# A change to a kernel

A Trainium2 kernel in Tile. Each change is traced through the code before it is run; then its result is given, and at the end why.

## The inputs

From the reference program:

~~~python
kernel_name = 'mk_prb_d1_jaxref_r8_0d6f52'
_drawn_inputs = setup_inputs
def setup_inputs(seed: int=0):
    np.random.seed(seed)
    _w = jnp.asarray
    def _L0_attn_setup():
        import jax, jax.numpy as jnp
        import numpy as np
        DIM_IN, DIM_K, DIM_V, N_QUERY = (128, 128, 128, 8)
        def _kaiming_uniform(key, shape):
            fan_in = shape[-2] if len(shape) > 1 else shape[-1]
            gain = 1.0 / np.sqrt(3.0)
            bound = gain * np.sqrt(3.0 / fan_in)
            return jax.random.uniform(key, shape, jnp.float32, -bound, bound)
        key = jax.random.key(seed)
        kx, kq, kk, kv, ko = jax.random.split(key, 5)
        x = jax.random.normal(kx, (4, 256, DIM_IN), dtype=jnp.float32)
        proj_q = _kaiming_uniform(kq, (N_QUERY, DIM_IN, DIM_K))
        proj_k = _kaiming_uniform(kk, (DIM_IN, DIM_K))
        proj_v = _kaiming_uniform(kv, (DIM_IN, DIM_V))
        proj_o = _kaiming_uniform(ko, (N_QUERY, DIM_IN, DIM_V))
        return {'x': x, 'proj_q': proj_q, 'proj_k': proj_k, 'proj_v': proj_v, 'proj_o': proj_o}
    _L0_attn_in = _L0_attn_setup()
    def _L0_ffn_setup():
        import jax, jax.numpy as jnp
        import numpy as np
        A, M, H = (4, 128, 128)
        E, N = (8, 512)
        key = jax.random.key(seed)
        kx, k1, k2 = jax.random.split(key, 3)
        x = jax.random.normal(kx, (A, M, H), dtype=jnp.float32)
        w1 = jax.random.normal(k1, (E, H, N), dtype=jnp.float32) * 0.02
        w2 = jax.random.normal(k2, (E, N, H), dtype=jnp.float32) * 0.02
        return {'x': x, 'w1': w1, 'w2': w2}
    _L0_ffn_in = _L0_ffn_setup()
    _d = {'L0_attn_x': _L0_attn_in['x'], 'L0_attn_proj_q': _L0_attn_in['proj_q'], 'L0_attn_proj_k': _L0_attn_in['proj_k'], 'L0_attn_proj_v': _L0_attn_in['proj_v'], 'L0_attn_proj_o': _L0_attn_in['proj_o'], 'L0_ffn_w1': _L0_ffn_in['w1'], 'L0_ffn_w2': _L0_ffn_in['w2']}
    _x0 = _d['L0_attn_x']
    _d['L0_attn_x'] = jax.random.normal(jax.random.fold_in(jax.random.key(seed), 1), (8, 1024, 128), dtype=_x0.dtype)
    del _x0
    return _d
def setup_inputs(seed=0):
    import zlib
    import numpy as np
    out = dict(_drawn_inputs(seed))
    spreads = {}
    factors = {}
    for name, (base, spread) in spreads.items():
        noise = np.random.default_rng([zlib.crc32(name.encode()), seed]).standard_normal(out[name].shape)
        drawn = base * np.exp(spread * noise) if base else spread * noise
        out[name] = jnp.asarray(drawn.astype(out[name].dtype))
    for name, factor in factors.items():
        out[name] = (out[name] * factor).astype(out[name].dtype)
    return out
~~~

## The kernel

This version passes the check below.

~~~python
from contextlib import ExitStack
import concourse.bass as bass
import concourse.tile as tile
from concourse import act_sets, mybir
from concourse.bass import ts
from concourse.masks import make_identity
from concourse._compat import with_exitstack
F32 = mybir.dt.float32
AF = mybir.ActivationFunctionType
ALU = mybir.AluOpType
AX = mybir.AxisListType
PSUM = bass.MemoryType.PSUM
@with_exitstack
def kernel_body(
    ctx: ExitStack,
    tc: tile.TileContext,
    x: bass.AP,
    proj_q: bass.AP,
    proj_k: bass.AP,
    proj_v: bass.AP,
    proj_o: bass.AP,
    w1: bass.AP,
    w2: bass.AP,
    out: bass.AP,
):
    nc = tc.nc
    ctx.enter_context(tc.manual_schedule())
    P = 128
    HP = P // 2
    EPS = 1e-5
    EXP_AND_LN = [s.name for s in act_sets.SETS].index("natural_log_exp_and_others")
    B, S, D = x.shape
    H = proj_q.shape[0]
    NE, _, NF = w1.shape
    NB = S // P
    GN = 4
    GS = GN * P
    NFC = NF // P
    Q = 32
    NQ = P // Q
    HC = NB // 2
    assert D == P and S == 2 * GS and NB == 2 * GN and NF == GS and H == 2 * GN
    assert NE * NFC == 32 and 2 <= B <= 8
    NS = B * H * NB
    LAG = 12
    const = ctx.enter_context(tc.tile_pool(name="const", bufs=1))
    batch = ctx.enter_context(tc.tile_pool(name="batch", bufs=2))
    late = ctx.enter_context(tc.tile_pool(name="late", bufs=1))
    rows = ctx.enter_context(tc.tile_pool(name="rows", bufs=3))
    work = ctx.enter_context(tc.tile_pool(name="work", bufs=2))
    small = ctx.enter_context(tc.tile_pool(name="small", bufs=4))
    ps_sc = ctx.enter_context(tc.tile_pool(name="ps_sc", bufs=2, space=PSUM))
    ps_acc = ctx.enter_context(tc.tile_pool(name="ps_acc", bufs=1, space=PSUM))
    def blocks(t):
        return t.rearrange("p (c d) -> p c d", d=P)
    def slot(name):
        return ps_sc.tile([P, S], F32, tag="sc", name=name)
    banks, pwf = [0], []
    def both_halves(dst, lhsT, rhs, start=True, stop=True):
        for half in range(2):
            r = ts(half, HP)
            nc.tensor.matmul(dst[r], lhsT=lhsT[:, r], rhs=rhs, start=start, stop=stop)
    def bank(name):
        banks[0] = (banks[0] + 1) % (3 if pwf else 4)
        return ps_acc.tile([P, GS], F32, tag=f"acc{banks[0]}", name=name)
    xs, xns, xnTs, qTs, vfs = {}, {}, {}, {}, {}
    def chunked(t):
        return t.rearrange("(c p) d -> p c d", p=P)
    def rows_tile(name):
        return rows.tile([P, NB, D], F32, tag="rows", name=name)
    def load_rows(b):
        xns[b] = rows_tile(f"xn_{b}")
        nc.sync.dma_start(xns[b], chunked(x[b]))
    def row_pieces(t, b, parts):
        if b == 0:
            per = t.rearrange("(r c q) d -> r q c d", r=NQ, q=Q)
            return [(ts(r, Q), slice(0, NB), per[r]) for r in range(NQ)]
        n = NB // parts
        order = range(parts) if b < B - 1 else reversed(range(parts))
        return [(slice(0, P), ts(k, n), chunked(t)[:, ts(i, n)]) for k, i in enumerate(order)]
    def load_x(b):
        xs[b] = late.tile([P, NB, D], F32, tag="x", name=f"x_{b}")
        for p, c, r in row_pieces(x[b], b, 1 if b < B - 1 else 2):
            nc.sync.dma_start(xs[b][p, c], r)
    def scratch(tag, size, pool=work, bufs=None):
        return pool.tile([P, size], F32, tag=tag, name=f"scratch_{tag}", bufs=bufs)
    TURNED = NQ * NB * Q * GN
    VF = GN * 7 * HC * HP
    s_q = scratch("turned", TURNED)
    wk, wq = s_q[:, :P], blocks(s_q[:, P : P + H * P])
    wkT = s_q[:, (H + 1) * P : (H + 2) * P]
    wqT = blocks(s_q[:, (H + 2) * P : (2 * H + 2) * P])
    wkqT = blocks(s_q[:, (H + 1) * P : (H + 3) * P])
    s_v = scratch("vf", VF, batch)
    wv, wo = s_v[:, :P], blocks(s_v[:, P : P + H * P])
    wvT = s_v[:, (H + 1) * P : (H + 2) * P]
    woT = blocks(s_v[:, (H + 2) * P : (2 * H + 2) * P])
    w1_turned = s_v[:, (2 * H + 2) * P : (2 * H + 2 + NE * NFC) * P]
    w1s = scratch("g0", TURNED)
    w2s = [blocks(scratch("f", TURNED // 2)) for _ in range(2)]
    nc.scalar.dma_start(wk, proj_k)
    nc.scalar.dma_start(wq[:, :1], proj_q[:1].rearrange("h d k -> d h k"))
    x_0 = late.tile([P, NB, D], F32, tag="x", name="x_0")
    for i in range(GN):
        nc.sync.dma_start(x_0[:, ts(i, 2)], chunked(x[0])[:, ts(i, 2)])
        if i == 1:
            nc.sync.dma_start(wq[:, 1:], proj_q[1:].rearrange("h d k -> d h k"))
    nc.sync.dma_start(wv, proj_v)
    nc.sync.dma_start(wo, proj_o.rearrange("h d v -> d h v"))
    nc.sync.dma_start(w1s.rearrange("p (e n) -> p e n", e=NE), w1.rearrange("e h n -> h e n"))
    for w, e in zip(w2s, (slice(0, NE // 2), slice(NE // 2, NE))):
        nc.sync.dma_start(
            w.rearrange("p (e c) h -> p e c h", c=NFC),
            w2[e].rearrange("e (c p) h -> p e c h", p=P),
        )
    idle = late.tile([P, GS], F32, tag="diff", name="idle")
    nc.gpsimd.memset(idle, 0.0)
    ident = const.tile([P, P], F32, tag="ident", name="ident")
    make_identity(nc, ident)
    eps = const.tile([P, 1], F32, tag="eps", name="eps")
    nc.gpsimd.memset(eps, EPS)
    warm = const.tile([P, 1], F32, tag="warm", name="warm")
    nc.scalar.add_instruction(
        mybir.InstLoadActFuncSet(
            name=nc.get_next_instruction_name(), act_func_set_id=EXP_AND_LN, ins=[], outs=[]
        )
    )
    nc.scalar.activation(warm, eps, AF.Exp)
    lo, hi = slice(0, HP), slice(HP, P)
    wqk = const.tile([P, H, P], F32, tag="wqk", name="wqk")
    wvo = const.tile([P, H, P], F32, tag="wvo", name="wvo")
    wf = const.tile([P, P], F32, tag="wf", name="wf")
    spread = const.tile([P, 3 * HP], F32, tag="spread", name="spread")
    moments = const.tile([P, B, NB, 2], F32, tag="moments", name="moments")
    rstd = const.tile([P, B, NB], F32, tag="rstd", name="rstd")
    def transposed(dst, srcs, name, copy):
        pt = blocks(bank(name))
        for c, src in enumerate(srcs):
            nc.tensor.transpose(pt[:, c, :], src, ident)
        copy(dst, pt[:, : len(srcs), :])
    def wqk_product(first, n):
        pt = blocks(bank(f"pwqk_{first}"))
        if first == 0:
            nc.tensor.matmul(pt[:, 0, :], lhsT=wqT[:, 0, :], rhs=wkT, start=True, stop=True)
        else:
            for c in range(n):
                both_halves(pt[:, c, :], wqT[:, first + c, :], wkT)
        nc.scalar.copy(wqk[:, first : first + n, :], pt[:, :n, :])
    def wvo_product(g):
        pt = bank(f"pwvo_{g}")
        both_halves(pt, wvT, woT[:, ts(g, GN), :])
        nc.scalar.copy(wvo[:, ts(g, GN), :], blocks(pt))
    wfT = s_v[:, :P]
    w1T = w1s.rearrange("p (j r i a) -> p j r i a", j=2, r=NQ, a=Q)
    def turn_w1(k):
        j, first = k // 2, k % 2 * NB
        src = w1s.rearrange("p (i k q) -> p i k q", k=NQ, q=Q)[:, ts(k, NB)]
        dst = w1_turned.rearrange("p (j k i a) -> p j i k a", j=2, k=NQ, a=Q)
        nc.vector.transpose(dst[:, j, first : first + NB], src)
    def move_w1(j):
        n = NE * NFC * Q // 2
        for r in range(NQ):
            for k in range(NQ):
                nc.sync.dma_start(
                    w1s[ts(k, Q), ts(j * NQ + r, n)], w1_turned[ts(r, Q), ts(j * NQ + k, n)]
                )
    def ffn_weights(k):
        if k == 0:
            pwf.append(ps_acc.tile([P, GS], F32, tag="acc3", name="pwf"))
        n = NE * NFC
        for i in range(8 * k, 8 * k + 8):
            w2_i = w2s[2 * i // n][:, i % (n // 2)]
            both_halves(pwf[0][:, :P], w2_i, w1T[:, 2 * i // n, :, i % (n // 2), :], i == 0, i == n - 1)
        if k == 3:
            nc.scalar.copy(wfT, pwf.pop()[:, :P])
    def row_stats(src, b, chunks):
        st = small.tile([P, len(chunks), 6], F32, tag="st", name=f"st_{b}_{chunks[0]}")
        for i, c in enumerate(chunks):
            nc.vector.bn_stats(st[:, i, :], src[:, c, :])
            nc.vector.bn_aggr(moments[:, b, c, :], st[:, i, :])
        rs = rstd[:, b, chunks[0] : chunks[-1] + 1]
        nc.scalar.activation(rs, moments[:, b, chunks[0] : chunks[-1] + 1, 1], AF.Ln, bias=eps)
        nc.scalar.activation(rs, rs, AF.Exp, scale=-0.5)
    def normalize(b, src, engine, chunks):
        for c in chunks:
            engine.tensor_scalar(
                xns[b][:, c, :],
                src[:, c, :],
                moments[:, b, c, 0:1],
                rstd[:, b, c : c + 1],
                ALU.subtract,
                ALU.mult,
            )
    turned_rows = {}
    def turn_rows(b):
        turned_rows[b] = rows_tile(f"xnt_{b}").rearrange("p a b -> p (a b)")
        nc.vector.transpose(
            turned_rows[b].rearrange("p (k c q) -> p c k q", k=NQ, q=Q),
            xns.pop(b).rearrange("p c (k q) -> p c k q", q=Q),
        )
    def move_rows(b, r):
        if r == 0:
            xnTs[b] = batch.tile([P, S], F32, tag="xnT", name=f"xnT_{b}")
        n = S // NQ
        for k in range(NQ):
            dst, src = xnTs[b][ts(k, Q)], turned_rows[b][ts(r, Q), ts(k, n)]
            if b < B - 1:
                nc.sync.dma_start(dst[:, ts(r, n)], src)
            else:
                dst = dst.rearrange("p (c r q) -> p r c q", r=NQ, q=Q)[:, r]
                nc.sync.dma_start(dst, src.rearrange("p (c q) -> p c q", q=Q))
        if r == NQ - 1:
            del turned_rows[b]
    def xn_t_pair(k, copy):
        if k == 0:
            xnTs[0] = batch.tile([P, S], F32, tag="xnT", name="xnT_0")
        pt = bank(f"pxn_0_{k}")
        for c in range(2):
            nc.tensor.transpose(pt[:, ts(c, P)], xns[0][:, 2 * k + c, :], ident)
        copy(xnTs[0][:, ts(k, 2 * P)], pt[:, : 2 * P])
    def queries(u, first=0, last=S, copy=nc.scalar.copy):
        b, h = divmod(u, H)
        if first == 0:
            qTs[u] = work.tile([P, S], F32, tag="qT", name=f"qT_{u}")
        n = last - first
        pq = slot(f"pq_{u}") if n == S else bank(f"pq_{u}_{first}")
        for c in range(0, n, GS):
            w = min(GS, n - c)
            both_halves(pq[:, c : c + w], wqk[:, h, :], xnTs[b][:, first + c : first + c + w])
        copy(qTs[u][:, first:last], pq[:, :n])
    def values(s, c):
        b, k = divmod(s, 2)
        if c == 0:
            vfs[s] = batch.tile([P, GN, 7, HC, HP], F32, tag="vf", name=f"vf_{s}")
        vf = vfs[s]
        if s == 0:
            pv = [bank(f"pv_{s}_{c}_{g}") for g in range(2)]
        else:
            both = slot(f"pv_{s}_{c}")
            pv = [both[:, ts(g, GS)] for g in range(2)]
        for g in range(2):
            both_halves(pv[g], xnTs[b][:, ts(c + g * HC, P)], wvo[:, ts(k, GN), :])
        v1, v2 = (t.rearrange("p (h j x) -> p h j x", h=GN, j=2) for t in pv)
        b11, b21, b22, t4, t1, t2, t3 = (vf[:, :, f, c] for f in range(7))
        b12 = t1
        nc.scalar.copy(vf[:, :, 0:5:4, c], v1)
        nc.scalar.copy(vf[:, :, 1:3, c], v2)
        nc.gpsimd.tensor_sub(t3, b22, b12)
        nc.gpsimd.tensor_sub(t1, b12, b11)
        nc.gpsimd.tensor_sub(t2, b22, t1)
        nc.gpsimd.tensor_sub(t4, b21, t2)
    sums, es, turned, g0s, g1s, f1s, f4s = {}, {}, {}, {}, {}, {}, {}
    pls = {}
    def logits_half(i, g):
        u, n = divmod(i, NB)
        if g == 0:
            pls[i] = slot(f"pl_{i}")
        both_halves(
            pls[i][:, ts(g, GS)], qTs[u][:, ts(n, P)], xnTs[u // H][:, ts(g, GS)]
        )
    def exponents(i):
        pl = pls.pop(i)
        nmax = small.tile([P, 1], F32, tag="nmax", name=f"nmax_{i}")
        nc.vector.reduce_max(nmax, pl, AX.X, negate=True)
        sums[i] = small.tile([P, 1], F32, tag="sums", name=f"sums_{i}")
        es[i] = work.tile([P, S], F32, tag="e", name=f"e_{i}")
        nc.scalar.activation(es[i], pl, AF.Exp, bias=nmax, accum_out=sums[i])
    def logits(i):
        logits_half(i, 0)
        logits_half(i, 1)
        exponents(i)
    def divide(i):
        rinv = small.tile([P, 1], F32, tag="rinv", name=f"rinv_{i}")
        nc.vector.reciprocal(rinv, sums.pop(i))
        nc.scalar.mul(es[i], es[i], rinv)
    def weights_t_pe(i):
        k, j = divmod(i, GN)
        u = k // 2
        if j == 0:
            g1s[u] = work.tile([P, NQ, NB, GN, Q], F32, tag="turned", name=f"g1_{u}")
        e = es.pop(i)
        pt = slot(f"pe_{i}")
        for c in range(NB):
            nc.tensor.transpose(pt[:, ts(c, P)], e[:, ts(c, P)], ident)
        for a, copy in enumerate((nc.scalar.copy, nc.vector.tensor_copy)):
            copy(
                g1s[u][:, :, ts(a, HC), j].rearrange("p r c q -> p c r q"),
                pt[:, ts(a, GS)].rearrange("p (c r q) -> p c r q", c=HC, q=Q),
            )
    def weights_t(i):
        k, j = divmod(i, GN)
        if j == 0:
            turned[k] = work.tile([P, NQ, NB, GN, Q], F32, tag="turned", name=f"turned_{k}")
        nc.vector.transpose(
            turned[k].rearrange("p k c t q -> p c k t q")[:, :, :, j, :],
            es.pop(i).rearrange("p (c k q) -> p c k q", k=NQ, q=Q),
        )
        if j == GN - 1:
            move_blocks(k)
    def move_blocks(k):
        src = turned.pop(k)
        u, g = divmod(k, 2)
        dst = work.tile(
            [P, NQ, NB, GN, Q], F32, tag=f"g{g}", name=f"g{g}_{u}", bufs=2 - g
        )
        (g1s if g else g0s)[u] = dst
        for r in range(NQ):
            for d in range(NQ):
                nc.sync.dma_start(dst[ts(d, Q), r], src[ts(r, Q), d])
    def key_half(t, a):
        return t[:, :, ts(a, HC)].rearrange("p r c t q -> p r c (t q)")
    def form(name, u):
        return work.tile([P, NQ, HC, GN * Q], F32, tag="f", name=f"{name}_{u}")
    def sum_early(u):
        if u < B * H - 1:
            f1s[u] = form("f1", u)
        else:
            f1s[u] = scratch("vf", VF, batch)[:, : TURNED // 2].rearrange(
                "p (r c x) -> p r c x", r=NQ, c=HC
            )
        nc.gpsimd.tensor_add(f1s[u], key_half(g0s[u], 0), key_half(g0s[u], 1))
    def sums_late(u, engine):
        x1, x2 = key_half(g0s[u], 0), key_half(g0s[u], 1)
        y1, y2 = key_half(g1s[u], 0), key_half(g1s[u], 1)
        engine.tensor_sub(x1, y1, x1)
        engine.tensor_sub(x2, f1s[u], y1)
        f4s[u] = form("f4", u)
        engine.tensor_sub(f4s[u], y2, x2)
    accs = {}
    def product(u, p, c):
        b, h = divmod(u, H)
        x1, x2 = key_half(g0s[u], 0), key_half(g0s[u], 1)
        y1, y2 = key_half(g1s[u], 0), key_half(g1s[u], 1)
        acc, half, f, w = {
            1: (0, 1, 0, y1),
            2: (0, 0, 1, y2),
            3: (2, 1, 2, f4s.get(u)),
            4: (3, c // 2, 3, x2),
            5: (1, 1, 4, f1s[u]),
            6: (2, 0, 5, x2),
            7: (1, 0, 6, x1),
        }[p]
        first, last = (0, HC - 1) if p != 4 else (2 * half, 2 * half + 1)
        if (b, acc) not in accs:
            accs[b, acc] = ps_acc.tile([P, GS], F32, tag=f"acc{acc}", name=f"acc{acc}_{b}")
        nc.tensor.matmul(
            accs[b, acc][ts(half, HP)],
            lhsT=vfs[u // GN][:, u % GN, f, c, :],
            rhs=w[:, :, c, :],
            start=(h == 0 and c == first),
            stop=(h == H - 1 and c == last),
        )
    def pair(u, j):
        if j < 2:
            product(u, 4, j)
            product(u, 4, j + 2)
        else:
            k, c = divmod(j - 2, HC)
            for p in ((2, 1), (7, 5), (6, 3))[k]:
                product(u, p, c)
    row_diffs, ends, ys, outs = {}, {}, {}, {}
    def row_diff(b):
        row_diffs[b] = late.tile([P, GS], F32, tag="diff", name=f"diff_{b}")
        nc.gpsimd.tensor_sub(row_diffs[b], xnTs[b][:, GS:], xnTs[b][:, :GS])
    def ffn(b, k):
        xn0, xn1 = xnTs[b][:, :GS], xnTs[b][:, GS:]
        terms = (
            ((0, lo, xn1), (1, hi, xn0)) if k == 0 else ((3, lo, xn0), (2, hi, row_diffs.pop(b)))
        )
        for acc, half, rows in terms:
            nc.tensor.matmul(
                accs[b, acc][half],
                lhsT=wf[:, half],
                rhs=rows.rearrange("d (t r q) -> d r t q", t=GN, q=Q),
                start=False,
                stop=False,
            )
    def in_order(t):
        return t.rearrange("p (r t q) -> p t r q", r=NQ, q=Q)
    def by_query(t):
        return t.rearrange("p (t r q) -> p t r q", t=GN, q=Q)
    def collect(b, n):
        if n == 0:
            tiles = [rows_tile(f"end{k}_{b}").rearrange("p a b -> p (a b)") for k in range(2)]
            ends[b] = [t[:, ts(k, GS)] for t in tiles for k in range(2)]
            ends[b].append(late.tile([P, GS], F32, tag="end", name=f"end_{b}"))
            ys[b] = tiles[1]
        p1, c1, y0, y1, c2 = (by_query(t) for t in ends[b])
        p4, p21, p75, p63 = ((b, k) for k in (3, 0, 1, 2))
        def top(k):
            return in_order(accs[k][lo])
        def bot(k):
            return in_order(accs[k][hi])
        add = nc.vector.tensor_add
        if n == 0:
            nc.scalar.copy(c1[lo], bot(p4))
        elif n == 1:
            add(c1[lo], top(p4), c1[lo])
            del accs[p4]
        elif n == 2:
            nc.scalar.copy(p1[hi], bot(p21))
            nc.scalar.copy(p1[lo], bot(p21))
        elif n == 3:
            add(c1[lo], bot(p21), c1[lo])
        elif n == 4:
            add(y1[lo], top(p21), p1[lo])
            del accs[p21]
        elif n == 5:
            add(c1[lo], top(p75), c1[lo])
        elif n == 6:
            add(c1[hi], bot(p75), p1[hi])
        elif n == 7:
            add(c2[hi], top(p75), c1[hi])
            del accs[p75]
        elif n == 8:
            add(y0[lo], top(p63), c1[lo])
        elif n == 9:
            add(y0[hi], top(p63), c2[hi])
        elif n == 10:
            add(y1[hi], bot(p63), c1[hi])
        elif n == 11:
            add(y1[hi], top(p63), y1[hi])
            del accs[p63]
    def turn_out(b):
        del ends[b]
        turned_rows[b] = rows_tile(f"yt_{b}").rearrange("p a b -> p (a b)")
        nc.vector.transpose(turned_rows[b], ys.pop(b))
    def move_out(b, r):
        if r == 0:
            outs[b] = rows_tile(f"out_{b}").rearrange("p a b -> p (a b)")
        n = S // NQ
        for k in range(NQ):
            nc.sync.dma_start(outs[b][ts(r, Q), ts(k, n)], turned_rows[b][ts(k, Q), ts(r, n)])
        if r == NQ - 1:
            del turned_rows[b]
    def finish(b):
        x_b = xs[b].rearrange("p c (k d) -> p c k d", k=NQ)
        y = outs.pop(b).rearrange("p (k c d) -> p c k d", k=NQ, d=Q)
        nc.gpsimd.tensor_add(x_b, y, x_b)
    def store(b):
        for p, c, r in row_pieces(out[b], b, 1):
            nc.sync.dma_start(r, xs[b][p, c])
        del xs[b]
    def ones_of_last_rows():
        nc.gpsimd.memset(spread, 0.0)
        for k in range(3):
            nc.gpsimd.tensor_copy(spread[lo, ts(k, HP)], ident[lo, lo])
        nc.gpsimd.tensor_copy(spread[hi, HP:P], ident[hi, hi])
    def last_rows(b, run):
        add = nc.vector.tensor_add
        tiles = [rows_tile(f"end{k}_{b}").rearrange("p a b -> p (a b)") for k in range(2)]
        p1, c1, y, x_ = (by_query(t[:, ts(k, GS)]) for t in tiles for k in range(2))
        p63 = rows_tile(f"end2_{b}").rearrange("p a b -> p (a b)")[:, :GS]
        def top(k):
            return in_order(accs[b, k][lo])
        def bot(k):
            return in_order(accs[b, k][hi])
        nc.scalar.copy(c1[lo], bot(3))
        sums_late(B * H - 1, nc.vector)
        add(c1[lo], top(3), c1[lo])
        run(len(jobs) - 8)
        nc.scalar.copy(p1[lo], bot(0))
        nc.scalar.copy(p1[hi], bot(0))
        add(x_[lo], top(0), p1[lo])
        add(c1[lo], p1[lo], c1[lo])
        run(4)
        add(y[lo], top(1), c1[lo])
        add(x_[hi], bot(1), p1[hi])
        add(y[hi], top(1), x_[hi])
        run(4)
        for k, copy in enumerate((nc.vector.tensor_copy, nc.scalar.copy)):
            t = slice(2 * k, 2 * k + 2)
            copy(by_query(p63)[:, t], in_order(accs[b, 2])[:, t])
        pos = [ps_sc.tile([P, S // GN], F32, tag="sc", name=f"po_{b}_{c}") for c in range(2)]
        for c, k in ((2, 3), (3, 0)):
            del accs[b, k]
            pos.append(ps_acc.tile([P, S // GN], F32, tag=f"acc{k}", name=f"po_{b}_{c}"))
        pos = [t.rearrange("p (k g d) -> p k g d", k=2, g=2) for t in pos]
        for c in range(GN):
            for g in range(2):
                first = (1 - g) * GS + c * P
                nc.tensor.matmul(
                    pos[c][:, :, g],
                    lhsT=tiles[1][:, first : first + P],
                    rhs=ident,
                    is_transpose=True,
                    start=(g == 0),
                    stop=False,
                )
        x_b = xs.pop(b).rearrange("p (g t) (k d) -> p t k g d", g=2, k=2)
        for c in range(GN):
            nc.tensor.matmul(
                pos[c].rearrange("p k g d -> p (k g d)")[:, HP:],
                lhsT=p63[:, ts(c, P)],
                rhs=spread,
                start=False,
                stop=True,
            )
            add(x_b[:, c], pos[c], x_b[:, c])
            if c % 2:
                for g, queue in enumerate((nc.sync, nc.scalar)):
                    rows_ = chunked(out[b])[:, (1 - g) * GN + c - 1 : (1 - g) * GN + c + 1]
                    src = x_b[:, c - 1 : c + 1, :, g].rearrange("p t k d -> p t (k d)")
                    queue.dma_start(rows_, src)
    def one(t):
        return t.rearrange("p (c x) -> p c x", c=1)
    pwqs = {}
    def turn_wq(first, last):
        pwqs[first] = blocks(bank(f"pwq_{first}"))
        for h in range(first, last):
            nc.tensor.transpose(pwqs[first][:, h - first, :], wq[:, h], ident)
    def copy_wq(first, last):
        nc.scalar.copy(wqT[:, first:last], pwqs.pop(first)[:, : last - first])
    def wo_part(g):
        heads = range(g * GN, (g + 1) * GN)
        transposed(woT[:, ts(g, GN)], [wo[:, h] for h in heads], f"pwo_{g}", nc.scalar.copy)
    CA, CB = range(GN), range(GN, NB)
    def keep_clock(*widths):
        for n in widths:
            nc.tensor.matmul(
                pidle[:, :n], lhsT=idle[:, :P], rhs=idle[:, :n], start=True, stop=True
            )
    def norm_pair(k):
        normalize(0, x_0, nc.vector, (2 * k, 2 * k + 1))
    def stats_pair(k):
        row_stats(x_0, 0, (2 * k, 2 * k + 1))
    pidle = slot("pidle")
    xns[0] = rows_tile("xn_0")
    keep_clock(GS)
    stats_pair(0)
    transposed(wkqT, [wk, wq[:, 0]], "pwk", nc.scalar.copy)
    keep_clock(P, P, P)
    stats_pair(1)
    wqk_product(0, 1)
    keep_clock(P, P)
    norm_pair(0)
    xn_t_pair(0, nc.scalar.copy)
    keep_clock(P)
    norm_pair(1)
    xn_t_pair(1, nc.scalar.copy)
    stats_pair(2)
    queries(0, 0, P)
    turn_wq(1, 4)
    stats_pair(3)
    logits_half(0, 0)
    copy_wq(1, 4)
    norm_pair(2)
    xn_t_pair(2, nc.scalar.copy)
    norm_pair(3)
    xn_t_pair(3, nc.vector.tensor_copy)
    turn_wq(4, 8)
    logits_half(0, 1)
    copy_wq(4, 8)
    wqk_product(1, 3)
    queries(0, P, GS)
    exponents(0)
    def turn_wf():
        pt = ps_acc.tile([P, P], F32, tag="acc2", name="pwf_t")
        nc.tensor.transpose(pt, wfT, ident)
        nc.scalar.copy(wf, pt)
    early = {
        0: [lambda: queries(0, GS, S)],
        1: [
            lambda: wqk_product(4, 4),
            lambda: queries(1, 0, GS),
            lambda: transposed(one(wvT), [wv], "pwv", nc.scalar.copy),
            lambda: wo_part(0),
        ],
        2: [lambda: queries(1, GS, S), lambda: wvo_product(0), lambda: wo_part(1)],
        3: [lambda: values(0, 0)],
        4: [lambda: values(0, 1)],
        5: [lambda: values(0, 2)],
        6: [lambda: values(0, 3)],
        7: [lambda: wvo_product(1)],
        8: [lambda: ffn_weights(0)],
        9: [lambda: ffn_weights(1)],
        10: [lambda: ffn_weights(2)],
        11: [lambda: ffn_weights(3)],
        13: [turn_wf],
    }
    PAIRS = (2, 2, 1, 2)
    COLLECT = {0: [0], 2: [1], 3: [2, 3], 4: [4], 6: [5], 7: [6, 7, 8], 8: [9], 10: [10], 11: [11]}
    FIRST_ROWS = 4
    ROWS = {
        0: lambda b: None if b == 1 else load_rows(b),
        4: lambda b: row_stats(xns[b], b, range(0, 3)),
        8: lambda b: row_stats(xns[b], b, range(3, 6)),
        12: lambda b: row_stats(xns[b], b, range(6, 8)),
        13: lambda b: normalize(b, xns[b], nc.gpsimd, CA),
        15: lambda b: normalize(b, xns[b], nc.gpsimd, CB),
    }
    jobs = []
    for u in range(B * H):
        jobs.extend((pair, u, j) for j in range(2 * (u == B * H - 1), 14))
        if u % H == H // 2:
            jobs.extend((ffn, u // H, k) for k in range(2))
    jobs.reverse()
    def run(n):
        for _ in range(n):
            job, *args = jobs.pop()
            job(*args)
    for i in range(NS):
        m = i % GN
        if i > 0:
            logits(i)
        for task in early.get(i, ()):
            task()
        if 0 <= i - 1 < NS - GN:
            weights_t(i - 1)
        divide(i)
        if i < 4:
            turn_w1(i)
        if i == 1:
            move_w1(0)
        if i == 3:
            load_rows(1)
            move_w1(1)
        v, n = divmod(i - LAG, NB)
        if n == 6 and v + 1 >= 0:
            sum_early(v + 1)
        if i >= LAG:
            run(PAIRS[m] + (n == 0 and v % H == H // 2 + 1) * 2)
            if n == 0:
                sums_late(v, nc.gpsimd)
        if NS - GN <= i - 1:
            weights_t_pe(i - 1)
        if i % NB == 0 and i > 0 and i // NB + 1 < B * H:
            queries(i // NB + 1)
        if i % NB == GN and i >= LAG:
            s, r = divmod(i + 20, 32)
            if s < 2 * B:
                values(s, r // NB)
        if i == 8:
            load_x(0)
        if i == NS // B:
            ones_of_last_rows()
        for b in range(1, B):
            r = i - FIRST_ROWS if b == 1 else i - (b - 2) * H * NB - 44
            if r in ROWS:
                ROWS[r](b)
            r = i - 20 if b == 1 else i - (b - 1) * H * NB
            if r in (0, 4, 8, 12):
                if r == 0:
                    turn_rows(b)
                move_rows(b, r // 4)
        b, r = divmod(i - 23, H * NB)
        if r == 0 and b < B:
            row_diff(b)
        b, r = divmod(i - 69, H * NB)
        if 0 <= b:
            for n in COLLECT.get(r, ()):
                collect(b, n)
            if r in (15, 19, 23, 27):
                if r == 15:
                    turn_out(b)
                move_out(b, (r - 15) // 4)
            elif r == 36:
                finish(b)
            elif r == 39:
                store(b)
            elif r == 43:
                load_x(b + 1)
    sum_early(B * H - 1)
    run(2)
    weights_t_pe(NS - 1)
    for j in range(2):
        pair(B * H - 1, j)
    last_rows(B - 1, run)
    assert not jobs and not ends and not xs and not es
_INS = [
    "L0_attn_x",
    "L0_attn_proj_q",
    "L0_attn_proj_k",
    "L0_attn_proj_v",
    "L0_attn_proj_o",
    "L0_ffn_w1",
    "L0_ffn_w2",
]
_OUTS = [((8, 1024, 128), "float32")]
def kernel(**inputs):
    import numpy as _np
    import concourse.bacc as _bacc
    import concourse.tile as _tile
    from concourse import mybir as _mybir
    from concourse.bass_utils import run_bass_kernel_spmd as _run
    nc = _bacc.Bacc("TRN2", target_bir_lowering=False, num_devices=1)
    arrays, args = {}, []
    for name in _INS:
        a = _np.ascontiguousarray(inputs[name])
        arrays[f"in_{name}_dram"] = a
        args.append(nc.dram_tensor(f"in_{name}_dram", a.shape, _mybir.dt.from_np(a.dtype), kind="ExternalInput").ap())
    for i, (shape, dtype) in enumerate(_OUTS):
        dt = _mybir.dt.from_np(_np.dtype(dtype))
        args.append(nc.dram_tensor(f"out_{i}_dram", shape, dt, kind="ExternalOutput").ap())
    with _tile.TileContext(nc) as tc:
        kernel_body(tc, *args)
    r = _run(nc, [arrays], core_ids=[0])
    got = tuple(r.results[0][f"out_{i}_dram"] for i in range(len(_OUTS)))
    return got[0]
~~~

## The check

Each version is built for the chip and then run in the instruction-level simulator with its race detector on. The run must end, and the outputs must be finite and agree with the reference within bounds. A version can fail by a data race, a semaphore race, a deadlock, NaN or inf, wrong values, a read of memory that it has not written, or a refusal by the build. The simulator fills memory that was never written with NaN and refuses most reads of bytes that still belong to an earlier tile. Tile gives a tile its slot at its first write; tiles of one tag take their slots in the order in which the code first writes them, while other ready work may be reordered; a deadlock over slots is found when the kernel is built.

## Change 1, to the kernel above

~~~diff
--- before.py
+++ after.py
@@ -49,6 +49,7 @@
     rows = ctx.enter_context(tc.tile_pool(name="rows", bufs=3))
     work = ctx.enter_context(tc.tile_pool(name="work", bufs=2))
     small = ctx.enter_context(tc.tile_pool(name="small", bufs=4))
+    dram = ctx.enter_context(tc.tile_pool(name="dram", bufs=1, space=bass.MemoryType.DRAM))
     ps_sc = ctx.enter_context(tc.tile_pool(name="ps_sc", bufs=2, space=PSUM))
     ps_acc = ctx.enter_context(tc.tile_pool(name="ps_acc", bufs=1, space=PSUM))
     def blocks(t):
@@ -61,7 +62,8 @@
             r = ts(half, HP)
             nc.tensor.matmul(dst[r], lhsT=lhsT[:, r], rhs=rhs, start=start, stop=stop)
     def bank(name):
-        banks[0] = (banks[0] + 1) % (3 if pwf else 4)
+        assert not pwf
+        banks[0] = (banks[0] + 1) % 4
         return ps_acc.tile([P, GS], F32, tag=f"acc{banks[0]}", name=name)
     xs, xns, xnTs, qTs, vfs = {}, {}, {}, {}, {}
     def chunked(t):
@@ -130,6 +132,7 @@
     wqk = const.tile([P, H, P], F32, tag="wqk", name="wqk")
     wvo = const.tile([P, H, P], F32, tag="wvo", name="wvo")
     wf = const.tile([P, P], F32, tag="wf", name="wf")
+    wfT = const.tile([P, P], F32, tag="wfT", name="wfT")
     spread = const.tile([P, 3 * HP], F32, tag="spread", name="spread")
     moments = const.tile([P, B, NB, 2], F32, tag="moments", name="moments")
     rstd = const.tile([P, B, NB], F32, tag="rstd", name="rstd")
@@ -150,27 +153,27 @@
         pt = bank(f"pwvo_{g}")
         both_halves(pt, wvT, woT[:, ts(g, GN), :])
         nc.scalar.copy(wvo[:, ts(g, GN), :], blocks(pt))
-    wfT = s_v[:, :P]
-    w1T = w1s.rearrange("p (j r i a) -> p j r i a", j=2, r=NQ, a=Q)
+    w1T = w1s.rearrange("p (r i a) -> p r i a", r=NQ, a=Q)
+    w1_way = dram.tile([P, NQ, NE * NFC, Q], F32, tag="w1", name="w1_turned")
     def turn_w1(k):
-        j, first = k // 2, k % 2 * NB
-        src = w1s.rearrange("p (i k q) -> p i k q", k=NQ, q=Q)[:, ts(k, NB)]
-        dst = w1_turned.rearrange("p (j k i a) -> p j i k a", j=2, k=NQ, a=Q)
-        nc.vector.transpose(dst[:, j, first : first + NB], src)
-    def move_w1(j):
-        n = NE * NFC * Q // 2
-        for r in range(NQ):
-            for k in range(NQ):
-                nc.sync.dma_start(
-                    w1s[ts(k, Q), ts(j * NQ + r, n)], w1_turned[ts(r, Q), ts(j * NQ + k, n)]
-                )
+        i = ts(k, NB)
+        turned_i = w1_turned.rearrange("p (k i a) -> p k i a", k=NQ, a=Q)[:, :, i]
+        nc.vector.transpose(
+            turned_i.rearrange("p k i a -> p i k a"),
+            w1s.rearrange("p (i k q) -> p i k q", k=NQ, q=Q)[:, i],
+        )
+        nc.sync.dma_start(w1_way[:, :, i], turned_i)
+    def load_w1_turned():
+        for k in range(NQ):
+            src = w1_way.rearrange("(r q) k i a -> k q r (i a)", q=Q)[k]
+            nc.sync.dma_start(w1s[ts(k, Q)].rearrange("q (r n) -> q r n", r=NQ), src)
     def ffn_weights(k):
         if k == 0:
-            pwf.append(ps_acc.tile([P, GS], F32, tag="acc3", name="pwf"))
+            pwf.append(ps_acc.tile([P, GS], F32, tag="acc2", name="pwf"))
         n = NE * NFC
         for i in range(8 * k, 8 * k + 8):
             w2_i = w2s[2 * i // n][:, i % (n // 2)]
-            both_halves(pwf[0][:, :P], w2_i, w1T[:, 2 * i // n, :, i % (n // 2), :], i == 0, i == n - 1)
+            both_halves(pwf[0][:, :P], w2_i, w1T[:, :, i, :], i == 0, i == n - 1)
         if k == 3:
             nc.scalar.copy(wfT, pwf.pop()[:, :P])
     def row_stats(src, b, chunks):
@@ -250,7 +253,7 @@
         nc.gpsimd.tensor_sub(t2, b22, t1)
         nc.gpsimd.tensor_sub(t4, b21, t2)
     sums, es, turned, g0s, g1s, f1s, f4s = {}, {}, {}, {}, {}, {}, {}
-    pls = {}
+    pls, spare = {}, []
     def logits_half(i, g):
         u, n = divmod(i, NB)
         if g == 0:
@@ -263,7 +266,12 @@
         nmax = small.tile([P, 1], F32, tag="nmax", name=f"nmax_{i}")
         nc.vector.reduce_max(nmax, pl, AX.X, negate=True)
         sums[i] = small.tile([P, 1], F32, tag="sums", name=f"sums_{i}")
-        es[i] = work.tile([P, S], F32, tag="e", name=f"e_{i}")
+        if i == NS - GN:
+            spare.append(scratch("vf", VF, batch))
+        if i < NS - GN:
+            es[i] = work.tile([P, S], F32, tag="e", name=f"e_{i}")
+        else:
+            es[i] = spare[0][:, ts(i + GN - NS, S)]
         nc.scalar.activation(es[i], pl, AF.Exp, bias=nmax, accum_out=sums[i])
     def logits(i):
         logits_half(i, 0)
@@ -315,7 +323,7 @@
         if u < B * H - 1:
             f1s[u] = form("f1", u)
         else:
-            f1s[u] = scratch("vf", VF, batch)[:, : TURNED // 2].rearrange(
+            f1s[u] = spare[0][:, TURNED : TURNED + TURNED // 2].rearrange(
                 "p (r c x) -> p r c x", r=NQ, c=HC
             )
         nc.gpsimd.tensor_add(f1s[u], key_half(g0s[u], 0), key_half(g0s[u], 1))
@@ -572,13 +580,14 @@
         5: [lambda: values(0, 2)],
         6: [lambda: values(0, 3)],
         7: [lambda: wvo_product(1)],
-        8: [lambda: ffn_weights(0)],
-        9: [lambda: ffn_weights(1)],
-        10: [lambda: ffn_weights(2)],
-        11: [lambda: ffn_weights(3)],
-        13: [turn_wf],
+        9: [lambda: ffn_weights(0)],
+        10: [lambda: ffn_weights(1)],
+        11: [lambda: ffn_weights(2)],
+        12: [lambda: ffn_weights(3)],
+        14: [turn_wf],
     }
     PAIRS = (2, 2, 1, 2)
+    LAST_PAIRS = (2, 1, 1, 1)
     COLLECT = {0: [0], 2: [1], 3: [2, 3], 4: [4], 6: [5], 7: [6, 7, 8], 8: [9], 10: [10], 11: [11]}
     FIRST_ROWS = 4
     ROWS = {
@@ -610,20 +619,16 @@
         divide(i)
         if i < 4:
             turn_w1(i)
-        if i == 1:
-            move_w1(0)
         if i == 3:
             load_rows(1)
-            move_w1(1)
+            load_w1_turned()
         v, n = divmod(i - LAG, NB)
         if n == 6 and v + 1 >= 0:
             sum_early(v + 1)
         if i >= LAG:
-            run(PAIRS[m] + (n == 0 and v % H == H // 2 + 1) * 2)
+            run((PAIRS if i < NS - GN else LAST_PAIRS)[m] + (n == 0 and v % H == H // 2 + 1) * 2)
             if n == 0:
                 sums_late(v, nc.gpsimd)
-        if NS - GN <= i - 1:
-            weights_t_pe(i - 1)
         if i % NB == 0 and i > 0 and i // NB + 1 < B * H:
             queries(i // NB + 1)
         if i % NB == GN and i >= LAG:
@@ -661,7 +666,10 @@
             elif r == 43:
                 load_x(b + 1)
     sum_early(B * H - 1)
-    run(2)
+    weights_t_pe(NS - 4)
+    weights_t_pe(NS - 3)
+    run(3)
+    weights_t_pe(NS - 2)
     weights_t_pe(NS - 1)
     for j in range(2):
         pair(B * H - 1, j)
~~~

### Trace

1. The hunks, in order.
 - Pool `dram` is new, `bufs=1`, in DRAM.
 - `bank` asserts `not pwf` and always cycles over acc0..acc3.
 - `wfT` becomes a const tile of 512 bytes per partition; it was `s_v[:, :P]`.
 - `w1T`, `turn_w1` and `load_w1_turned` send turned w1 from `w1_turned` through `w1_way` in DRAM to `w1s`. `move_w1` goes.
 - `pwf` moves from acc3 to acc2, and its rhs becomes `w1T[:, :, i, :]`.
 - The last four `es` become slices of a `vf` tile, `spare[0]`, and the last `f1s` becomes another slice of it.
 - `early` moves `ffn_weights` to trips 9..12 and `turn_wf` to 14.
 - `LAST_PAIRS` is used in the last four trips; `weights_t_pe` moves behind the loop; `run(2)` becomes `run(3)`.

2. Space. The growth is small, but the total is near the limit, so bytes per partition are added with small tiles padded to 32.
 - const: ident 512, eps and warm 64, wqk and wvo 8192, wf and wfT 1024, spread 768, moments 512, rstd 256 = 11328.
 - batch: vf 2*28672 and xnT 2*4096 = 65536.
 - late: 4096+2048+2048 = 8192. rows: 3*4096 = 12288.
 - work: turned 32768, g0 32768, g1 16384, f 16384, qT 8192, e 8192 = 114688.
 - small: st 4*96 and three tags of 4*32 = 768.
 - Sum 212800, against 224 KiB less the 16 KiB carveout, 212992, which the Trainium skill's SBUF page calls approximately the usable size. It fits by less than 200 bytes. Coarser padding or further library constants could use that up; the printed lines do not settle it.

3. Does the way through DRAM keep the layout? `w1s[h, i*128+k*32+q]` with h = 32r+a is turned in 32x32 blocks, so `w1_turned[32r+q, k, i, a]` holds W[32r+a, i, 32k+q]. Source and destination are both [128,8,4,32]. The DMA copies this to `w1_way` under the same indices. For each k the load reads `(r q) k i a -> k q r (i a)`, shape [32,4,1024], into partitions 32k..32k+31 of `w1s` as `(r n)`. Then `w1s[32k+q, r, i, a]` is W[32r+a, i, 32k+q], and `w1T[:, :, i, :]` has columns h = 32r+a in order. This closes.

4. Is all of `w1_way` written before it is read? `turn_w1(0..3)` covers i slices 0..7, 8..15, 16..23 and 24..31, at trips 0..3. `load_w1_turned()` follows `turn_w1(3)` at trip 3. The DMA page warns that one queue does not order a DMA behind an earlier DMA's write. Here the dependency is on a pool tile that every access names (`w1_way[:, :, i]`, `w1_way.rearrange`), so Tile emits the completion waits. The four reads of `w1s` by transposes precede its overwrite in the same tile's history. The SBUF destination steps partitions only in dim 0; the `(r q)` split is on the DRAM side, which that page allows.

5. Slots taken from the weights.
 - `w1s` has tag g0, two slots. `g0_0` comes at trip 4 in the other slot. `g0_1` comes from `weights_t(11)` at trip 12 and needs `w1s` free. Its last reader, `ffn_weights(3)`, is in trip 12's early tasks, before `weights_t(11)`.
 - `w2s[0]` is read by k=0,1 at trips 9 and 10. `sum_early(0)` comes at trip 10 (divmod(-2,8) = (-1,6)) after the early tasks.
 - `w2s[1]` is read by k=2,3 at trips 11 and 12. `f4_0` is made by `sums_late(0)` at trip 12, later still.
 Each new owner waits only for instructions issued before it, so no cycle arises. `s_v` goes to `vf_1` at trip 12; its readers ended with the stores to `w1_way` and `wvo_product(1)` at trip 7.

6. PSUM bank acc2. `pwf` opens at trip 9 and its copy to `wfT` is at trip 12. `bank` callers in between: `queries(2)` at trip 8 covers S and takes `slot`, and `values(1, 0)` at trip 12 takes `slot` too. So the assert holds. Jobs start at trip 12 with `pair(0,0)` and `pair(0,1)` on acc3, which `pwf` no longer holds. Trips 13 and 14 use acc0, trip 15 ends acc0 and starts acc1. acc2 is first used by p=6,3 at j=10, trip 17. `pwf_t` at trip 14 comes before that. The `start` flags of `pwf` go per 64-partition half, with i==0 first in each, and no other group is open in that bank. `wf` is written at trip 14, and the first `ffn` job follows u=4.

7. `wfT`: written by `nc.scalar.copy(wfT, ...)` at trip 12 and read by `turn_wf` at 14. All 128 by 128 elements are written.

8. The spare tile. VF = 7168 and TURNED = 4096 elements. Trips 508..511 use `ts(0..3, 1024)`, elements 0..4095; the last `f1` uses 4096..6143. They are disjoint and inside the tile. Whose slot is it? The order of tag vf is `s_v`, `vf_0` .. `vf_15`, spare, so spare takes the slot of `vf_14`, read by u = 56..59. At trip 508, v is 62, so those products are already issued. No `values` call follows, since (508+20)//32 = 16 is not below 2*B. `spare.append` at trip 508 precedes the use after the loop.

9. Tail transposes. `weights_t(507)` at trip 508 ends `g0s[63]` through `move_blocks(126)`. Trips 509..511 do no `weights_t`. After the loop `weights_t_pe(508)` has j=0 and allocates `g1_63` in tag turned, taking the slot of `turned_125`, moved long before. `es` for 508..511 were divided in their own trips. The score slots alternate, and each new tile waits for copies or an exponent already issued. All four g1 columns j=0..3 are written before `sums_late` in `last_rows`.

10. Job count. Suspicion: does fewer pairs leave `last_rows` misaligned? Trips 508..511 run 2+1+1+1 = 5 (u=62, j=0..4), and `run(3)` takes j=5..7. Left: j=8..13, six, and u=63 j=2..13, twelve: 18. `run(len(jobs) - 8)` runs ten, ending at u=63 j=5, the end of acc0. The two `run(4)` then cover acc1 and acc2. `bot(0)` is therefore read after its last product. Pairs (63,0) and (63,1) close acc3 before `bot(3)`; u=62's acc3 work was done at trip 508. `es` is emptied by the four pops, so the final assert holds.

11. In weighing the result, no fault was found. The riskiest new access is the read of `w1_way` back into `w1s`, closed by `turn_w1(i)` for i < 4 before `load_w1_turned()` and by tile dependencies. What remains uncertain is the SBUF margin of less than 200 bytes. The forecast is a pass, with a build refusal for space as the main alternative.

Verdict before the run: it passes the check (chance of passing: 83 in 100).

### Result

The version passed the check. It also gave the right result on a Trainium2 chip.

## Why change 1 passed

A near version deadlocked:

~~~text
DeadlockException: Deadlock detected!
Tile vf_1_659 (needed by I-665, InstTensorCopy from kernel.py::249) is waiting for a slot of tag 'vf' of pool 'batch' (bufs=2); all of that tag's slots are held by scratch_vf_84, vf_0_317.
Tile pl_14_700 (needed by I-701, InstMatmult from kernel.py::63) is waiting for a slot of tag 'sc' of pool 'ps_sc' (bufs=2); all of that tag's slots are held by pl_13_680, pv_1_0_660.
If the tiles on a line above must be live at the same time, raise bufs= for their tag or give some of them another tag.
  line 703, in kernel: with _tile.TileContext(nc) as tc:
~~~

From that version to this one:

~~~diff
--- before.py
+++ after.py
@@ -133,4 +133,5 @@
     wvo = const.tile([P, H, P], F32, tag="wvo", name="wvo")
     wf = const.tile([P, P], F32, tag="wf", name="wf")
+    wfT = const.tile([P, P], F32, tag="wfT", name="wfT")
     spread = const.tile([P, 3 * HP], F32, tag="spread", name="spread")
     moments = const.tile([P, B, NB, 2], F32, tag="moments", name="moments")
@@ -153,5 +154,4 @@
         both_halves(pt, wvT, woT[:, ts(g, GN), :])
         nc.scalar.copy(wvo[:, ts(g, GN), :], blocks(pt))
-    wfT = s_v[:, :P]
     w1T = w1s.rearrange("p (r i a) -> p r i a", r=NQ, a=Q)
     w1_way = dram.tile([P, NQ, NE * NFC, Q], F32, tag="w1", name="w1_turned")
~~~

The weak place is `vf_1`. `s_v`, `vf_0` and `vf_1` share tag vf with `bufs=2`, so the first write of `vf_1` in `values(1, 0)` at trip 12 needs every reader of `s_v` finished. With `wfT = const.tile(...)`, the last ones are the stores to `w1_way` and `wvo_product(1)`, all issued earlier.

The near version had `wfT = s_v[:, :P]`, which `turn_wf` reads at trip 14, after `logits(14)`. Its message names both waits: `vf_1` wants a slot held by `scratch_vf_84` and `vf_0`, and `pl_14` wants one held by `pl_13` and `pv_1_0`. The code supplies the rest. `pv_1_0` is freed only after its copies into `vf_1`, and those wait on `s_v`. Likely, `pl_13` waits on its exponent, queued on the scalar engine behind those copies. The transpose in `turn_wf` stands behind the `pl_14` matmul on the tensor engine.

The kernel before the change also kept `wfT` in `s_v`, but ran `turn_wf` at trip 13: only `pv_1_0` and `pl_13` came first, and two slots suffice. This change moves it to 14, so the const tile is needed. The deciding rule, from the message and the code, is that a slot is not reused until its old tile's last reader has run, and that reader must not stand behind the new tile's waiters.

The trace in hindsight. Step 5 decided it: "its readers ended with the stores to `w1_way` and `wvo_product(1)` at trip 7" is true only because `wfT` left `s_v`. The trace never says so; step 7 checks only the write and read of `wfT`, and the two-slot limit of `sc` with `turn_wf` at 14 is not examined.

Step 6 is false in "`bank` callers in between: `queries(2)` at trip 8": `pwf` opens at trip 9, and trip 8 is before it. `values(1, 0)` also follows the `pwf.pop()` of trip 12, so no such caller lies in between; the assert still holds.

The recount of step 2 gives 212800 and a margin of less than 200 bytes; the build settles that doubt. The counts of steps 8, 9 and 10 stand.

To carry over. When a task is moved to a later trip, list every shared slot its operands keep alive, and check whether the slot's next owner, or tiles queued ahead of the task, would wait on it. Here one trip later used up the two `sc` slots unless `wfT` had its own tile.
